# A change to a kernel

A Trainium2 kernel in raw Bass. Each change is traced through the code before it is run; then its result is given, and at the end why.

## The inputs

The reference program's inputs, by name, type and shape:

~~~text
L0_attn_x: float32 [8, 1024, 256]
L0_attn_norm_w: float32 [256]
L0_attn_in_proj_w: float32 [1024, 256]
L0_attn_conv_w: float32 [512, 4]
L0_attn_conv_b: float32 [512]
L0_attn_x_proj_w: float32 [48, 512]
L0_attn_dt_proj_w: float32 [512, 16]
L0_attn_dt_proj_b: float32 [512]
L0_attn_A_log: float32 [512, 16]
L0_attn_D: float32 [512]
L0_attn_out_proj_w: float32 [256, 512]
L0_ffn_gate_w: float32 [16, 256]
L0_ffn_ws_in: float32 [256, 256]
L0_ffn_vs_in: float32 [256, 256]
L0_ffn_ws_out: float32 [256, 256]
L0_ffn_e_win: float32 [16, 256, 128]
L0_ffn_e_vin: float32 [16, 256, 128]
L0_ffn_e_wout: float32 [16, 128, 256]
L0_c: float32 [8, 256]
L0_wmod: float32 [256, 1536]
~~~

## The kernel

This version passes the check below. Parts that the changes do not touch are left out, as marked.

~~~python
from contextlib import ExitStack
import numpy as np
import concourse.bass as bass
from concourse import mybir
F32 = mybir.dt.float32
F16 = mybir.dt.float16
ALU = mybir.AluOpType
ACT = mybir.ActivationFunctionType
AX = mybir.AxisListType
BATCH, SEQ, DM = 8, 1024, 256
DI, NS, CONV, RANK = 512, 16, 4, 16
NE, TOPK, HID = 16, 4, 128
P = 128
CH = 512
NJ = CH // P
NC = BATCH * SEQ // CH
NB = DI // P
NK = DM // P
XD = RANK + 3 * NS
AT_C = RANK + 2 * NS
# ... lines 21 to 28 stand in the diff
    out = []
    for s in range(NS):
        out += [(4 * s - 5.414, ("b_cast", t, s)), (4 * s - 4.944, ("b_evac", t, s))]
# ... lines 32 to 38 stand in the diff
    return out
def prepare_steps(t):
    out = [(0, ("x_load", t))]
    for j in range(NJ):
        out.append((1 + 0.5 * j, ("x_stat", t, j)))
    out += [(3.5, ("x_rstd", t))] + [(4.5 + 0.3 * j, ("x_norm", t, j)) for j in range(NJ)]
    out += [(6.117, ("x_scale", t)), (6.117 + 1, ("x_shift", t))]
    out += [(8 + 0.3 * j, ("h_square", t, j)) for j in range(NJ)]
    out += [(10, ("h_rms", t)), (10.5, ("r_gate", t)), (11.5, ("r_add", t)), (11.6, ("r_store", t))]
    for j in range(NJ):
        out.append((12.5 + 0.4 * j, ("h_scale", t, j)))
    for k in range(NK):
        out += [(14.5 + 2 * k, ("hn_t", t, k)), (14.5 + 0.1 + 2 * k, ("hn_high", t, k)), (14.5 + 0.2 + 2 * k, ("hn_low", t, k))]
    for b in range(NB):
        at = 19.136 + 3.2 * b
        out += [(at, ("xi", t, b)), (at + 0.1, ("xi_center", t, b)), (at + 0.2, ("xi_copy", t, b)),
                (at + 0.3, ("halo", t, b))]
        out += [(at + 1.138 + 0.6 * n, ("tap", t, b, n)) for n in range(CONV - 1)]
        out += [(at + 2.7, ("u_tanh", t, b)), (at + 2.7 + 0.8, ("u", t, b))]
    out += [(34.0, ("xd", t)), (34.0 + 0.5, ("xd_evac", t))]
    out += [(35, ("xd_t", t)), (35.1, ("xd_t_evac", t)), (35.2, ("b_high", t)), (35.3, ("b_low", t))]
    for b in range(NB):
        out += [(41.0 + 0.8 * b, ("dtp", t, b)), (41.0 + 0.2 + 0.8 * b, ("dt_bias", t, b))]
        out += [(SOFT + 3.6 + b, ("delta", t, b)), (SOFT + 4.3 + 1.5 * b, ("du", t, b)),
                (SOFT + 5.8 + 1.5 * b, ("skip", t, b))]
        out += [(SOFT + 7 + 1.5 * b, ("skip_t", t, b)), (SOFT + 7.1 + 1.5 * b, ("skip_evac", t, b))]
    out += [(SOFT + at, (name, t, half)) for at, name, half in ((0, "soft_exp", 0), (1.5, "soft_exp", 1), (3, "soft_ln", 0), (3.01, "soft_ln", 1))]
    return out
def mix_steps(t):
    out = [(-0.9, ("r_load", t))]
    for j in range(NJ):
        at = -0.905 + 1.045 * j
        early = Z_AHEAD if t and j < 2 else 0.0
        out += [(at - early, ("z", t, j)), (at + 0.1 - early, ("z_tanh", t, j)), (at + 0.3 - early, ("z_gate", t, j))]
        out.append((at + (Y_LATE if t else Y_SOON), ("y_gate", t, j)))
        out += [(at + 1.5, ("y_t", t, j)), (at + 1.55, ("y_evac", t, j))]
        out += [(at + 2.205, ("op", t, j)), (at + 2.205 + 0.2, ("op_gate", t, j)), (at + 2.205 + 0.25, ("x1", t, j)), (at + 2.8, ("x1_stat", t, j))]
# ... lines 76 to 80 left out
    first, tick = 12.0, 51.872 / UNITS
    for u in range(UNITS):
        at = first + tick * u
        out += [(at, ("expert_in", t, u)), (at + 0.1, ("e_tanh", t, u)), (at + 0.368, ("e_act", t, u)),
                (at + 0.4, ("e_mul", t, u)), (at + 0.5, ("e_weigh", t, u)),
                (at + 0.685 + tick, ("e_t", t, u)), (at + 0.9 + tick, ("e_evac", t, u)),
                (at + 0.6 + 2 * tick, ("expert_out", t, u))]
        if u % (2 * NPAIR) == 2 * NPAIR - 1:
            out += [(at + 0.65 + 2 * tick, ("out_gate", t, u // (2 * NPAIR))), (at + 0.66 + 2 * tick, ("out_add", t, u // (2 * NPAIR))),
                    (at + 0.67 + 2 * tick, ("out_store", t, u // (2 * NPAIR)))]
# ... lines 91 to 94 left out
SLOT = 4 * NS + 3.236
def schedule(slots, load_mod_p, load_mod_m, first_block):
    out = [(SLOT * t - 0.95, t, 0, ("mod_m_load", t)) for t in load_mod_m]
    out += [(SLOT * t - LEAD_P + 0.5, t, 0, ("mod_p_load", t)) for t in load_mod_p]
    if first_block:
        out.append((SLOT - 2, 0, 0, ("eout_load",)))
        for n in range(NPAIR):
            at = SLOT + 2 + 6.5 * n
            out += [(at - 10, 0, 0, ("ein_load", n)), (at, 0, 0, ("ein_high", n)), (at + 0.6, 0, 0, ("ein_low", n))]
    for t, (s, p, m) in enumerate(slots):
# ... lines 105 to 107 left out
        if p is not None:
            steps += [(at - (LEAD_P0 if t == 0 else LEAD_P), what) for at, what in prepare_steps(t)]
        if m is not None:
            steps += [(at - LEAD_M if t == 0 else at, what) for at, what in mix_steps(t)]
        out += [(SLOT * t + at, t, n, what) for n, (at, what) in enumerate(steps)]
    order = [what for _, _, _, what in sorted(out, key=lambda x: (x[0], x[1], x[2]))]
    placed, done, filled = [], set(), {"wide": [], "narrow": []}
    for what in order:
        if what in done:
            continue
        ring, depth = ("wide", NWIDE) if what[0] in WIDE else ("narrow", NNARROW) if what[0] in NARROW else (None, 0)
# ... lines 119 to 129 left out
SPLIT = [(k, first, second) for k in range(NK) for first, second in ((0, 0), (0, 1), (1, 0))]
# ... lines 131 to 134 left out
def fills(order, names):
    return {what: n for n, what in enumerate(w for w in order if w[0] in names)}
def adaln_block(nc, x, norm_w, in_w, conv_w, conv_b, xproj_w, dt_w, dt_b, a_log, d_skip, out_w,
                gate_w, e_in, e_out, c_t, w_mod, out):
    ctx = ExitStack()
    with ctx:
        def sb(name, shape, dtype=F32):
            return ctx.enter_context(nc.sbuf_tensor(name, shape, dtype))
        def pb(name, shape):
            return ctx.enter_context(nc.psum_tensor(name, shape, F32))
        in_w16 = [sb(f"in_w_{n}", [P, NK, 2 * DI], F16) for n in ("high", "low")]
# ... lines 146 to 149 left out
        dtw_sb = sb("dtw_sb", [NBT, DI])
# ... lines 151 to 155 left out
        dtb_sb = sb("dtb_sb", [P, NB])
        skip_sb = sb("skip_sb", [P, NB])
        a_sb = sb("a_sb", [P, NB, NS])
        ident = sb("ident", [P, P])
        minus_half = sb("minus_half", [P, NJ])
        restart = sb("restart", [P, NJ, NE])
        mod_p = sb("mod_p", [P, 3, DM])
        mod_m = sb("mod_m", [P, 4, DM])
        hnT = [sb(f"hnT_{n}", [P, 2, NK, CH], F16) for n in ("high", "low")]
        xi_pad = sb("xi_pad", [P, 2, CONV - 1 + CH])
        halo_sb = sb("halo_sb", [P, NB, CONV - 1])
        conv = sb("conv", [P, 2, CH])
        r_sb = conv[:, :, :].rearrange("p a (b n) -> p (a b) n", n=DM)
        th_p = sb("th_p", [P, 2, CH])
        u_sb = sb("u_sb", [P, NB, CH])
        x_sb = th_p[:, :, :].rearrange("p a (b n) -> p (a b) n", n=DM)
        xdT = th_p[0:NBT, 1, :]
        delta = sb("delta", [P, 2, NB, CH])
        xd_sb = sb("xd_sb", [P, 2, NJ, XD])
        bT = sb("bT", [NBT, 2, CH], F16)
        du_sb = sb("du_sb", [P, 2, NB, CH])
        y_sb = sb("y_sb", [P, 2, NJ, DI])
        h_sb = u_sb[:, 0:2, :].rearrange("p a (b n) -> p (a b) n", n=DM)
# ... lines 179 to 185 stand in the diff
        zg = sb("zg", [P, 2, DI])
        yT = xi_pad[:, :, 0:CH].rearrange("p a (b n) -> p a b n", n=P)
        x1 = sb("x1", [P, NJ, DM])
        gated = sb("gated", [P, 2, DM])
        h2 = zg[:, :, :].rearrange("p a (b n) -> p (a b) n", n=DM)
        h2T = [sb(f"h2T_{n}", [P, NK, CH], F16) for n in ("high", "low")]
        act = sb("act", [P, 3, 2, HID])
        hidT = sb("hidT", [P, 2, 2, P])
        g_sb = sb("g_sb", [P, NJ, NE])
        rt = [sb(f"rt{n}", [P, NJ, NE]) for n in range(4)]
        rt_small = [sb(f"rt_small{n}", [P, NJ]) for n in range(2)]
        top = sb("top", [P, NJ, 8])
        weigh = sb("weigh", [P, NJ, 2 * NPAIR])
        bn = sb("bn", [P, 2, NJ, 6])
        mv = sb("mv", [P, 2, NJ, 2])
# ... lines 201 to 210 stand in the diff
                "mod_in_p", "mod_in_m", "x_in", "r_out", "r_in", "y_out",
                "x_bn", "x_mv", "x_rstd_tmp", "x_rstd_done", "x_norm_done", "h_made", "h_squared", "h_rms_done",
                "r_gated", "r_made", "h_scaled", "xi_centered", "halo_set", "tapped", "u_tanhed", "u_made",
                "halo_saved", "hn_high_done", "h2_high_done", "xd_t_read", "b_low_done", "soft_abs", "soft_exped", "soft_done", "delta_made", "du_made", "skip_made",
                "x1_bn", "x1_mv", "x1_rstd_done", "x1_normed", "h2_made", "z_tanhed", "z_gated", "y_gated",
                "x1_made", "logit_exped", "router_step", "router_done",
                "e_tanhed", "e_acted", "e_weighed", "expert_out_done", "out_gated", "out_added",
                "exp_done", "scaled_done", "c_scaled", "c_added", "scan_done", "carried", "rows_full", "gathered",
                *(f"{ring}_{what}{n}" for ring, depth in (("wide", NWIDE), ("narrow", NNARROW)) for what in ("full", "free")
                  for n in range(depth)))
        sem = {name: ctx.enter_context(nc.semaphore(name)) for name in SEMS}
        def clear_semaphores():
            engines = (nc.sync, nc.gpsimd, nc.scalar, nc.vector, nc.tensor)
            for n, s in enumerate(sem.values()):
                engines[n % len(engines)].sem_clear(s)
            nc.all_engine_barrier()
        wmod_sb = y_sb[:, :, :, :].rearrange("p a j n -> p (a j n)")[:, 0:NK * 6 * DM]
        wmod_sb = wmod_sb.rearrange("p (k n) -> p k n", k=NK)
        ct_sb = th_p[:, 0, 0:NK * BATCH].rearrange("p (k b) -> p k b", k=NK)
        ct_half = th_p[:, 1, 0:NK * BATCH].rearrange("p (k b) -> p k b", k=NK)
        ct_tanh = conv[:, 0, 0:NK * BATCH].rearrange("p (k b) -> p k b", k=NK)
        mod_row = db_sb[0:BATCH, 0:2, :].rearrange("b j n -> b (j n)")
        mod_row2 = db_sb[0:BATCH, 3, :]
        mod_tmp = db_sb[0:BATCH, 2, :]
        in_raw = states[:, 0:4, :].rearrange("p a n -> p (a n)").rearrange("p (k n) -> p k n", k=NK)
# ... lines 236 to 241 left out
        with nc.Block() as block:
            @block.sync
            def _(sp):
                for dst, src in LOADS:
                    sp.dma_start(dst, src).then_inc(sem["weights_in"], 16)
                sp.wait_ge(sem["mod_made"], 11)
                rows = [mod_row[:, 512 * n:512 * n + 512] for n in range(2)] + [mod_row2]
# ... lines 249 to 252 left out
            def _(pool):
                pool.memset(ident[:, :], 0.0).then_inc(sem["const_made"], 1)
# ... lines 255 to 264 left out
                pool.affine_select(out=ident[:, :], in_=ident[:, :], compare_op=ALU.not_equal, fill=1.0, base=0,
# ... lines 266 to 268 left out
            def _(act_e):
                act_e.wait_ge(sem["weights_in"], 16 * len(LOADS))
                act_e.activation(a_sb[:, :, :], a_sb[:, :, :], ACT.Exp).then_inc(sem["act_made"], 1)
                act_e.activation(ct_tanh, ct_sb, ACT.Tanh, scale=0.5).then_inc(sem["act_made"], 1)
            @block.vector
            def _(v):
                v.wait_ge(sem["weights_in"], 16 * len(LOADS))
                v.tensor_scalar(ct_half, ct_sb, 0.5, None, ALU.mult).then_inc(sem["folded"], 1)
                v.wait_ge(sem["folded"], 1)
                v.wait_ge(sem["act_made"], 2)
                v.scalar_tensor_tensor(ct_half, ct_tanh, 1.0, ct_half, ALU.add, ALU.mult).then_inc(sem["mod_made"], 1)
                for k in range(NK):
                    v.tensor_scalar(in_raw[:, k, :], in_raw[:, k, :], norm_sb[:, k:k + 1], LIFT, ALU.mult, ALU.mult).then_inc(sem["folded"], 1)
                v.tensor_scalar(convw_sb[:, :, :], convw_sb[:, :, :], 0.5 / LIFT, None, ALU.mult).then_inc(sem["folded"], 1)
                v.tensor_scalar(convb_sb[:, :], convb_sb[:, :], 0.5, None, ALU.mult).then_inc(sem["folded"], 1)
                v.tensor_scalar(out_sb[:, :, :], out_sb[:, :, :], 0.5 / LIFT, None, ALU.mult).then_inc(sem["folded"], 1)
                v.tensor_scalar(a_sb[:, :, :], a_sb[:, :, :], -1.0, None, ALU.mult).then_inc(sem["folded"], 1)
                v.tensor_scalar(gate_raw, gate_raw, LIFT, None, ALU.mult).then_inc(sem["folded"], 1)
                v.wait_ge(sem["folded"], NK + 6)
                v.tensor_copy(in_w16[0][:, :, :], in_raw).then_inc(sem["in_split"], 1)
                v.tensor_copy(gate_w16[0][:, :, :], gate_raw).then_inc(sem["in_split"], 1)
                v.wait_ge(sem["in_split"], 2)
                v.tensor_tensor(in_w16[1][:, :, :], in_raw, in_w16[0][:, :, :], ALU.subtract).then_inc(sem["in_split"], 1)
                v.tensor_tensor(gate_w16[1][:, :, :], gate_raw, gate_w16[0][:, :, :], ALU.subtract).then_inc(sem["in_split"], 1)
# ... lines 293 to 299 stand in the diff
                gates = [mod_row[:, 2 * DM:3 * DM], mod_row2[:, DM:2 * DM]]
                for n, g in enumerate(gates):
                    v.tensor_scalar(mod_tmp[:, DM * n:DM * n + DM], g, 0.0, 2.0, ALU.is_ge, ALU.mult).then_inc(sem["mod_made"], 1)
                v.wait_ge(sem["mod_made"], 8)
                v.tensor_scalar(mod_tmp, mod_tmp, 1.0, None, ALU.subtract).then_inc(sem["mod_made"], 1)
                v.wait_ge(sem["mod_made"], 9)
                for n, g in enumerate(gates):
                    v.tensor_tensor(g, g, mod_tmp[:, DM * n:DM * n + DM], ALU.mult).then_inc(sem["folded"], 1)
                v.wait_ge(sem["folded"], NK + 8)
                for n, g in enumerate(gates):
                    v.scalar_tensor_tensor(g, g, 0.25, mod_tmp[:, DM * n:DM * n + DM], ALU.max, ALU.mult).then_inc(sem["mod_made"], 1)
# ... lines 311 to 317 stand in the diff
                last.then_inc(sem["mod_mm"], 1)
        clear_semaphores()
        def run_slots(slots, load_mod_p, load_mod_m, first_block=False):
            order = schedule(slots, load_mod_p, load_mod_m, first_block)
            wide = fills(order, WIDE)
            narrow = fills(order, NARROW)
            def rows_in(load_mod, t):
                return sum(n <= t for n in load_mod)
            def stages_before(t, kind):
                return sum(slots[n][kind] is not None for n in range(t))
            def nS(t):
                return stages_before(t, 0)
            def nP(t):
                return stages_before(t, 1)
            def nM(t):
                return stages_before(t, 2)
            def wide_bank(key):
                return wide_ps[wide[key] % NWIDE][:, :]
            def wide_room(key):
                return sem[f"wide_free{wide[key] % NWIDE}"], wide[key] // NWIDE
            def wide_full(key):
                return sem[f"wide_full{wide[key] % NWIDE}"], wide[key] // NWIDE + 1
            def wide_read(key):
                return sem[f"wide_free{wide[key] % NWIDE}"], wide[key] // NWIDE + 1
            def narrow_bank(key):
                return narrow_ps[narrow[key] % NNARROW][:, :]
            def narrow_room(key):
                return sem[f"narrow_free{narrow[key] % NNARROW}"], narrow[key] // NNARROW
            def narrow_full(key):
                return sem[f"narrow_full{narrow[key] % NNARROW}"], narrow[key] // NNARROW + 1
            def narrow_read(key):
                return sem[f"narrow_free{narrow[key] % NNARROW}"], narrow[key] // NNARROW + 1
# ... lines 350 to 359 left out
            with nc.Block() as block:
# ... lines 361 to 402 left out
                def _(pool):
# ... lines 404 to 423 left out
                    def du(t, b):
                        pool.wait_ge(sem["delta_made"], NB * nP(t) + b + 1)
                        pool.tensor_tensor(du_sb[:, slots[t][1][0], b, :], delta[:, slots[t][1][0], b, :], u_sb[:, b, :], ALU.mult).then_inc(sem["du_made"], 1)
                    def scaled(t, s, b):
# ... lines 428 to 432 left out
                        pool.tensor_tensor(db_sb[:, b, :], du_sb[:, slots[t][0][0], b, :], b_sb[:, s % 2, :], ALU.mult).then_inc(sem["scaled_done"], 1)
                    def c_add(t, s):
# ... lines 435 to 439 left out
                        place = y_sb[:, slots[t][0][0], NJ - 1, :]
                        pool.tensor_tensor(place, place, c_rows[:, n % 2, :], ALU.add).then_inc(sem["c_added"], 1)
                    def y_gate(t, j):
                        pool.wait_ge(*wide_read(("z", t, j)))
                        if nS(t):
                            pool.wait_ge(sem["gathered"], nS(t) * NS * (NJ - 1))
                            pool.wait_ge(sem["c_added"], nS(t) * NS)
                        place = y_sb[:, slots[t][2][0], j, :]
                        pool.tensor_tensor(place, place, zg[:, j % 2, :], ALU.mult).then_inc(sem["y_gated"], 1)
# ... lines 449 to 454 left out
                    def e_weigh(t, u):
                        pool.wait_ge(sem["router_done"], nM(t) + 1)
                        pool.wait_ge(*wide_read(("expert_in", t, u)))
                        place = act[:, u % 3, :, :]
                        pool.tensor_tensor(place, place, weigh[:, tile_of(u), 2 * pair_of(u):2 * pair_of(u) + 2].unsqueeze(2).broadcast_to([P, 2, HID]),
                                           ALU.mult).then_inc(sem["e_weighed"], 1)
                    own = [0]
                    walk({"x_rstd": x_rstd, "h_rms": h_rms, "r_gate": r_gate, "r_add": r_add, "du": du,
                          "scaled": scaled, "c_add": c_add, "y_gate": y_gate, "x1_rstd": x1_rstd, "e_weigh": e_weigh})
                @block.scalar
                def _(ac):
# ... lines 466 to 472 left out
                    def h_scale(t, j):
# ... lines 474 to 476 left out
                        ac.activation(h_sb[:, j, :], h_sb[:, j, :], ACT.Copy, scale=rms[:, 1, j:j + 1]).then_inc(sem["h_scaled"], 1)
                    def hn_high(t, k):
# ... lines 479 to 482 left out
                        ac.activation(hnT[0][:, slots[t][1][0], k, :], narrow_bank(("hn_t", t, k)), ACT.Copy).then_inc(sem["hn_high_done"], 1)
# ... lines 484 to 491 left out
                    def xi_copy(t, b):
# ... lines 493 to 499 left out
                        ac.activation(xi_pad[:, b % 2, CONV - 1:], wide_bank(key), ACT.Copy).then_inc(wide_read(key)[0], 1)
# ... lines 501 to 507 left out
                    def xd_t_evac(t):
                        ac.wait_ge(sem["u_made"], NB * (nP(t) + 1))
                        ac.wait_ge(*narrow_full(("xd_t", t)))
                        ac.activation(xdT, narrow_bank(("xd_t", t))[0:NBT, :], ACT.Copy).then_inc(sem["xd_t_read"], 1)
                    def b_high(t):
                        if nS(t):
                            ac.wait_ge(sem["scaled_done"], NB * NS * nS(t))
                        ac.wait_ge(*narrow_full(("xd_t", t)))
                        ac.activation(bT[:, slots[t][1][0], :], narrow_bank(("xd_t", t))[0:NBT, :], ACT.Copy).then_inc(narrow_read(("xd_t", t))[0], 1)
                    def dt_bias(t, b):
                        key = ("dtp", t, b)
                        ac.wait_ge(*wide_full(key))
                        ac.activation(delta[:, slots[t][1][0], b, :], wide_bank(key), ACT.Identity, bias=dtb_sb[:, b:b + 1]).then_inc(wide_read(key)[0], 1)
                    def soft_exp(t, half):
                        n = 2 * nP(t) + half
                        for b in range(NB):
                            ac.wait_ge(*wide_read(("dtp", t, b)))
                        ac.wait_ge(sem["b_low_done"], nP(t) + 1)
                        place = (th_p, conv)[half][:, :, :]
                        ac.activation(place, delta[:, slots[t][1][0], 2 * half:2 * half + 2, :], ACT.Abs).then_inc(sem["soft_abs"], 1)
                        ac.wait_ge(sem["soft_abs"], n + 1)
                        ac.activation(place, place, ACT.Exp, scale=-1.0).then_inc(sem["soft_exped"], 1)
                    def soft_ln(t, half):
                        ac.wait_ge(sem["soft_exped"], 2 * nP(t) + half + 1)
                        place = (th_p, conv)[half][:, :, :]
                        ac.activation(place, place, ACT.Ln, bias=1.0).then_inc(sem["soft_done"], 1)
                    def b_evac(t, s):
                        ac.wait_ge(sem["scaled_done"], max(0, NB * (NS * nS(t) + s - 1)))
                        ac.wait_ge(*wide_full(("b_cast", t, s)))
                        ac.activation(b_sb[:, s % 2, :], wide_bank(("b_cast", t, s)), ACT.Copy).then_inc(wide_read(("b_cast", t, s))[0], 1)
                    def c_scale(t, s):
# ... lines 539 to 545 stand in the diff
                        ac.activation(u_sb[:, b, :], u_sb[:, b, :], ACT.Copy, scale=skip_sb[:, b:b + 1]).then_inc(sem["skip_made"], 1)
                    def skip_evac(t, b):
                        if slots[t][2] is not None:
                            ac.wait_ge(*narrow_full(("y_t", t, NJ - 1)))
                        ac.wait_ge(*narrow_full(("skip_t", t, b)))
                        ac.activation(y_sb[:, slots[t][1][0], :, b * P:b * P + P],
                                      narrow_bank(("skip_t", t, b)).rearrange("p (j n) -> p j n", j=NJ), ACT.Copy).then_inc(narrow_read(("skip_t", t, b))[0], 1)
                    def exp(t, s, b):
                        n = (NS * nS(t) + s) * NB + b
# ... lines 555 to 561 stand in the diff
                        n = NJ * nM(t) + j
                        ac.wait_ge(*wide_full(key))
                        ac.wait_ge(sem["y_gated"], max(0, n - 1))
                        if nM(t):
                            last = [q for q in range(t) if slots[q][2] is not None][-1]
                            for k in range(NK):
                                ac.wait_ge(*narrow_full(("h2_t", last, k)))
                        ac.activation(zg[:, j % 2, :], wide_bank(key), ACT.Tanh, scale=0.5 / LIFT).then_inc(sem["z_tanhed"], 1)
                    def y_evac(t, j):
                        ac.wait_ge(*narrow_full(("y_t", t, j)))
                        if j >= 2:
                            ac.wait_ge(*wide_full(("op", t, j - 2)))
                        elif nP(t):
                            ac.wait_ge(sem["tapped"], (CONV - 1) * NB * nP(t))
                            ac.wait_ge(sem["halo_saved"], NB * nP(t))
                        ac.activation(yT[:, j % 2, :, :], narrow_bank(("y_t", t, j)).rearrange("p (b n) -> p b n", b=NB), ACT.Copy).then_inc(narrow_read(("y_t", t, j))[0], 1)
                    def h2_high(t, k):
                        ac.wait_ge(*narrow_full(("h2_t", t, k)))
                        if nM(t):
                            last = [n for n in range(t) if slots[n][2] is not None][-1]
                            ac.wait_ge(*wide_full(("expert_in", last, UNITS - 1)))
                            ac.wait_ge(*wide_full(("expert_in", last, UNITS - 2)))
                        ac.activation(h2T[0][:, k, :], narrow_bank(("h2_t", t, k)), ACT.Copy).then_inc(sem["h2_high_done"], 1)
                    def logit_exp(t):
# ... lines 586 to 589 left out
                        ac.activation(g_sb[:, :, :], wide_bank(key)[:, 0:NJ * NE].rearrange("p (j e) -> p j e", j=NJ), ACT.Exp, scale=-1.0 / LIFT).then_inc(wide_read(key)[0], 1)
# ... lines 591 to 601 left out
                    def e_evac(t, u):
# ... lines 603 to 605 left out
                        ac.activation(hidT[:, u % 2, :, :], narrow_bank(("e_t", t, u))[:, 0:2 * P].rearrange("p (e n) -> p e n", e=2), ACT.Copy).then_inc(narrow_read(("e_t", t, u))[0], 1)
                    def ein_high(n):
                        ac.wait_ge(sem[f"ein_in{n % 2}"], 16 * (n // 2 + 1))
                        ac.activation(ein_w16[0][:, :, n, :], ein_raw[n % 2], ACT.Copy, scale=LIFT).then_inc(sem["ein_high_done"], 1)
                    walk({"ein_high": ein_high, "h_square": h_square, "h_scale": h_scale, "hn_high": hn_high, "xi_center": xi_center,
                          "xi_copy": xi_copy, "u_tanh": u_tanh, "xd_t_evac": xd_t_evac, "b_high": b_high, "dt_bias": dt_bias, "soft_exp": soft_exp, "soft_ln": soft_ln,
                          "b_evac": b_evac, "c_scale": c_scale, "skip": skip, "skip_evac": skip_evac, "exp": exp, "z_tanh": z_tanh, "y_evac": y_evac,
                          "h2_high": h2_high, "logit_exp": logit_exp, "e_tanh": e_tanh, "e_evac": e_evac})
                @block.vector
                def _(v):
# ... lines 616 to 636 left out
                    def halo(t, b):
                        n = NB * nP(t) + b
                        par = slots[t][1][0]
# ... lines 640 to 644 left out
                        if par == 0:
# ... lines 646 to 652 left out
                        v.tensor_copy(halo_sb[:, b, :], xi_pad[:, b % 2, CH:CH + CONV - 1]).then_inc(sem["halo_saved"], 1)
                    def tap(t, b, k):
# ... lines 655 to 657 left out
                        place = conv[:, b % 2, :]
                        v.scalar_tensor_tensor(place, xi_pad[:, b % 2, k:k + CH], convw_sb[:, b, k:k + 1], place, ALU.mult, ALU.add).then_inc(sem["tapped"], 1)
# ... lines 660 to 666 left out
                    def xd_evac(t):
                        key = ("xd", t)
                        v.wait_ge(*wide_full(key))
                        v.tensor_copy(xd_sb[:, slots[t][1][0], :, :], wide_bank(key)[:, 0:NJ * XD].rearrange("p (j n) -> p j n", j=NJ)).then_inc(wide_read(key)[0], 1)
                    def delta_(t, b):
                        n = NB * nP(t) + b
                        v.wait_ge(sem["soft_done"], 2 * nP(t) + b // 2 + 1)
                        place = delta[:, slots[t][1][0], b, :]
                        v.scalar_tensor_tensor(place, place, 0.0, soft_place(b), ALU.max, ALU.add).then_inc(sem["delta_made"], 1)
                    def hn_low(t, k):
                        v.wait_ge(sem["hn_high_done"], NK * nP(t) + k + 1)
                        par = slots[t][1][0]
                        v.tensor_tensor(hnT[1][:, par, k, :], narrow_bank(("hn_t", t, k)), hnT[0][:, par, k, :], ALU.subtract).then_inc(narrow_read(("hn_t", t, k))[0], 1)
                    def h2_low(t, k):
                        v.wait_ge(sem["h2_high_done"], NK * nM(t) + k + 1)
                        v.tensor_tensor(h2T[1][:, k, :], narrow_bank(("h2_t", t, k)), h2T[0][:, k, :], ALU.subtract).then_inc(narrow_read(("h2_t", t, k))[0], 1)
                    def b_low(t):
                        v.wait_ge(sem["xd_t_read"], nP(t) + 1)
                        v.wait_ge(*narrow_read(("xd_t", t)))
                        place = bT[32:NBT, slots[t][1][0], :]
                        v.tensor_tensor(place, xdT[32:NBT, :], place, ALU.subtract).then_inc(sem["b_low_done"], 1)
                    def scan(t, s, b):
                        n = (NS * nS(t) + s) * NB + b
                        par = slots[t][0][0]
                        v.wait_ge(sem["exp_done"], n + 1)
                        v.wait_ge(sem["scaled_done"], n + 1)
                        v.wait_ge(sem["rows_full"], max(0, (n // NB - 1) * NJ))
                        v.wait_ge(sem["carried"], carries(n // NB - 2))
                        first = 0.0
# ... lines 696 to 702 stand in the diff
                        return sum(max(0, min(NS, step + 1 - NS * nS(t))) for t in halves)
                    def carry_(t, s):
                        if slots[t][0][0] == 1:
                            return
                        n = NS * nS(t) + s
                        v.wait_ge(sem["scan_done"], NB * (n + 1))
                        at = n % 2 * NB
                        v.tensor_copy(carry[:, s, :], states[:, at:at + NB, CH - 1]).then_inc(sem["carried"], 1)
                    def gather(t, s, j):
                        step = NS * nS(t) + s
                        par = slots[t][0][0]
                        v.wait_ge(sem["rows_full"], NJ * step + j + 1)
                        v.wait_ge(sem["gathered"], max(0, (NJ - 1) * (step - 1) + j + 1))
# ... lines 716 to 722 stand in the diff
                        v.wait_ge(sem["z_tanhed"], NJ * nM(t) + j + 1)
                        place = zg[:, j % 2, :]
                        v.scalar_tensor_tensor(place, place, 1.0, wide_bank(key), ALU.add, ALU.mult).then_inc(wide_read(key)[0], 1)
                    def op_gate(t, j):
                        key = ("op", t, j)
                        v.wait_ge(*wide_full(key))
                        v.wait_ge(sem["mod_in_m"], 16 * rows_in(load_mod_m, t))
                        v.wait_ge(sem["x1_made"], max(0, NJ * nM(t) + j - 1))
                        v.tensor_tensor(gated[:, j % 2, :], wide_bank(key)[:, 0:DM], mod_m[:, 0, :], ALU.mult).then_inc(wide_read(key)[0], 1)
                    def x1_(t, j):
                        v.wait_ge(*wide_read(("op", t, j)))
                        v.wait_ge(sem["r_in"], 16 * (nM(t) + 1))
                        v.tensor_tensor(x1[:, j, :], x1[:, j, :], gated[:, j % 2, :], ALU.add).then_inc(sem["x1_made"], 1)
                    def x1_stat(t, j):
                        v.wait_ge(sem["x1_made"], NJ * nM(t) + j + 1)
                        if nM(t):
                            v.wait_ge(sem["x1_normed"], NJ * nM(t))
                        v.bn_stats(bn[:, 1, j, :], x1[:, j, :]).then_inc(sem["x1_bn"], 1)
                        v.wait_ge(sem["x1_bn"], NJ * nM(t) + j + 1)
                        v.bn_aggr(mv[:, 1, j, :], bn[:, 1, j, :]).then_inc(sem["x1_mv"], 1)
                    def x1_norm(t, j):
                        v.wait_ge(sem["x1_rstd_done"], nM(t) + 1)
                        v.wait_ge(sem["y_gated"], NJ * (nM(t) + 1))
# ... lines 746 to 789 left out
                    def e_act(t, u):
                        key = ("expert_in", t, u)
                        v.wait_ge(sem["e_tanhed"], UNITS * nM(t) + u + 1)
                        place = act[:, u % 3, :, :]
                        hin = wide_bank(key).rearrange("p (e a h) -> p e a h", e=2, a=2)[:, :, 0, :]
                        v.scalar_tensor_tensor(place, place, 1.0, hin, ALU.add, ALU.mult).then_inc(sem["e_acted"], 1)
                    def e_mul(t, u):
                        key = ("expert_in", t, u)
                        v.wait_ge(sem["e_acted"], UNITS * nM(t) + u + 1)
                        place = act[:, u % 3, :, :]
                        vin = wide_bank(key).rearrange("p (e a h) -> p e a h", e=2, a=2)[:, :, 1, :]
                        v.tensor_tensor(place, place, vin, ALU.mult).then_inc(wide_read(key)[0], 1)
# ... lines 802 to 806 left out
                    def out_add(t, q):
                        v.wait_ge(sem["out_gated"], 2 * nM(t) + q + 1)
                        place = x1[:, 2 * q:2 * q + 2, :]
                        v.tensor_tensor(place, place, gated[:, :, :], ALU.add).then_inc(sem["out_added"], 1)
# ... lines 811 to 815 left out
                    walk({"ein_low": ein_low, "x_stat": x_stat, "x_norm": x_norm, "x_scale": x_scale, "x_shift": x_shift, "halo": halo, "tap": tap,
                          "u": u, "xd_evac": xd_evac, "delta": delta_, "hn_low": hn_low, "h2_low": h2_low, "b_low": b_low, "scan": scan, "carry": carry_, "gather": gather,
# ... lines 818 to 821 left out
                def _(pe):
                    def hn_t(t, k):
                        pe.wait_ge(sem["h_scaled"], NJ * (nP(t) + 1))
                        pe.wait_ge(*narrow_room(("hn_t", t, k)))
                        for n in range(NJ):
                            last = pe.transpose(narrow_bank(("hn_t", t, k))[:, n * P:n * P + P], h_sb[:, n, k * P:k * P + P], ident[:, :])
                        last.then_inc(narrow_full(("hn_t", t, k))[0], 1)
                    def xi(t, b):
# ... lines 830 to 832 left out
                        for n, (k, w, h) in enumerate(SPLIT):
# ... lines 834 to 844 left out
                        last.then_inc(wide_full(key)[0], 1)
                    def xd_t(t):
                        pe.wait_ge(*wide_read(("xd", t)))
                        pe.wait_ge(*narrow_room(("xd_t", t)))
                        for n in range(NJ):
                            last = pe.transpose(narrow_bank(("xd_t", t))[0:NBT, n * P:n * P + P], xd_sb[:, slots[t][1][0], n, 0:NBT], ident[:, :])
                        last.then_inc(narrow_full(("xd_t", t))[0], 1)
                    def dtp(t, b):
                        key = ("dtp", t, b)
                        pe.wait_ge(sem["xd_t_read"], nP(t) + 1)
                        pe.wait_ge(*wide_room(key))
                        pe.matmul(wide_bank(key), dtw_sb[:, b * P:b * P + P], xdT, start=True, stop=True).then_inc(wide_full(key)[0], 1)
                    def skip_t(t, b):
                        pe.wait_ge(sem["skip_made"], NB * nP(t) + b + 1)
                        pe.wait_ge(*narrow_room(("skip_t", t, b)))
                        for n in range(NJ):
                            last = pe.transpose(narrow_bank(("skip_t", t, b))[:, n * P:n * P + P], u_sb[:, b, n * P:n * P + P], ident[:, :])
                        last.then_inc(narrow_full(("skip_t", t, b))[0], 1)
                    def b_cast(t, s):
                        key = ("b_cast", t, s)
                        if nP(t):
                            pe.wait_ge(sem["b_low_done"], nP(t))
                        pe.wait_ge(*wide_room(key))
                        pe.matmul(wide_bank(key), select[:, s:s + 1].broadcast_to([NBT, P]), bT[:, slots[t][0][0], :], start=True, stop=True).then_inc(wide_full(key)[0], 1)
# ... lines 869 to 880 stand in the diff
                        pe.wait_ge(*wide_room(key))
                        for n, (k, h, w) in enumerate(SPLIT):
                            last = pe.matmul(wide_bank(key), hnT[h][:, slots[t][2][0], k, j * P:j * P + P], in_w16[w][:, k, DI:2 * DI],
                                             start=(n == 0), stop=(n == len(SPLIT) - 1))
                        last.then_inc(wide_full(key)[0], 1)
                    def y_t(t, j):
                        pe.wait_ge(sem["y_gated"], NJ * nM(t) + j + 1)
                        pe.wait_ge(*narrow_room(("y_t", t, j)))
                        for n in range(NB):
                            last = pe.transpose(narrow_bank(("y_t", t, j))[:, n * P:n * P + P], y_sb[:, slots[t][2][0], j, n * P:n * P + P], ident[:, :])
                        last.then_inc(narrow_full(("y_t", t, j))[0], 1)
                    def op(t, j):
                        key = ("op", t, j)
                        pe.wait_ge(*narrow_read(("y_t", t, j)))
                        pe.wait_ge(*wide_room(key))
                        for b in range(NB):
                            last = pe.matmul(wide_bank(key)[:, 0:DM], yT[:, j % 2, b, :], out_sb[:, b, :], start=(b == 0), stop=(b == NB - 1))
                        last.then_inc(wide_full(key)[0], 1)
                    def h2_t(t, k):
                        pe.wait_ge(sem["h2_made"], 2 * (nM(t) + 1))
                        pe.wait_ge(*narrow_room(("h2_t", t, k)))
                        for n in range(NJ):
                            last = pe.transpose(narrow_bank(("h2_t", t, k))[:, n * P:n * P + P], h2[:, n, k * P:k * P + P], ident[:, :])
                        last.then_inc(narrow_full(("h2_t", t, k))[0], 1)
                    def logit(t):
# ... lines 906 to 908 left out
                        for j in range(NJ):
                            for n, (k, h, w) in enumerate(SPLIT):
# ... lines 911 to 913 left out
                    def expert_in(t, u):
# ... lines 915 to 917 left out
                        for n, (k, h, w) in enumerate(SPLIT):
# ... lines 919 to 921 left out
                    def e_t(t, u):
                        pe.wait_ge(sem["e_weighed"], UNITS * nM(t) + u + 1)
                        pe.wait_ge(*narrow_room(("e_t", t, u)))
                        for n in range(2):
                            last = pe.transpose(narrow_bank(("e_t", t, u))[:, n * P:n * P + P], act[:, u % 3, n, :], ident[:, :])
                        last.then_inc(narrow_full(("e_t", t, u))[0], 1)
                    def expert_out(t, u):
                        pe.wait_ge(*narrow_read(("e_t", t, u)))
                        first = u % (2 * NPAIR) == 0
                        if first:
                            pe.wait_ge(sem["out_gated"], 2 * nM(t) + u // (2 * NPAIR))
                        for n in range(2):
                            last = pe.matmul(moe_ps[:, u % 2, :], hidT[:, u % 2, n, :], eout_sb[:, 2 * pair_of(u) + n, :],
                                             start=first and n == 0, stop=pair_of(u) == NPAIR - 1 and n == 1, skip_group_check=True)
# ... lines 936 to 944 left out
        with nc.Fori(0, BATCH // 2 - 1) as i:
            run_slots(full(0, 4 * i) + full(1, 4 * i), {0: 2 * i + 1, 2: 2 * i + 2}, {0: 2 * i, 2: 2 * i + 1})
        run_slots(full(0, NC - 4) + [((1, NC - 1), None, (0, NC - 2)), (None, None, (1, NC - 1))],
                  {0: BATCH - 1}, {0: BATCH - 2, 2: BATCH - 1})
_INS = ("x", "norm_w", "in_w", "conv_w", "conv_b", "xproj_w", "dt_w", "dt_b", "a_log", "d_skip", "out_w",
        "gate_w", "e_in", "e_out", "c_t", "w_mod")
def kernel(L0_attn_x, L0_attn_norm_w, L0_attn_in_proj_w, L0_attn_conv_w, L0_attn_conv_b, L0_attn_x_proj_w,
# ... lines 952 to 967 left out
    dt_w = np.zeros((NBT, DI), a["L0_attn_dt_proj_w"].dtype)
# ... lines 969 to 997 left out
    return np.ascontiguousarray(got.transpose(0, 2, 1, 3)).reshape(BATCH, SEQ, DM)
~~~

## The check

Each version is built for the chip and then run in the instruction-level simulator with its race detector on. The run must end, and the outputs must be finite and agree with the reference within bounds. A version can fail by a data race, a semaphore race, a deadlock, NaN or inf, wrong values, a read of memory that it has not written, or a refusal by the build. The simulator fills memory that was never written with NaN and refuses most reads of bytes that still belong to an earlier tile.

## Change 1, to the kernel above

~~~diff
--- before.py
+++ after.py
@@ -21,8 +21,8 @@
 NBT = RANK + 2 * NS
 LIFT = 64.0
 NPAIR = NE // 2 + 1
-NDA = 4
-NWIDE, NNARROW = 3, 2
+NDA = 2
+NWIDE, NNARROW = 3, 1
 UNITS = NPAIR * NJ
 EPS = 1e-5
 def scan_steps(t):
@@ -32,7 +32,7 @@
         for b in range(NB):
             out += [(4 * s - 3.49 + b, ("scaled", t, s, b)), (4 * s - 2.24 + b, ("exp", t, s, b)), (4 * s + b + 0.2, ("scan", t, s, b))]
         for j in range(NJ):
-            at = 4 * s + 4.114 + 0.725 * j
+            at = 4 * s + 4.114 + j
             out += [(at + 0.11, ("rows", t, s, j)), (at + 0.156, ("gather", t, s, j))] if j < NJ - 1 else \
                    [(at + 0.11, ("rows", t, s, j)), (at + 0.145, ("c_scale", t, s)), (at + 0.892, ("c_add", t, s))]
         out.append((4 * s + 3.25, ("carry", t, s)))
@@ -179,7 +179,6 @@
         square = conv[:, 0, 0:DM]
         b_sb = sb("b_sb", [P, 2, CH])
         db_sb = sb("db_sb", [P, NB, CH])
-        da_sb = sb("da_sb", [P, NDA, CH])
         states = sb("states", [P, 2 * NB, CH])
         c_rows = sb("c_rows", [P, 2, DI])
         carry = sb("carry", [P, NS, NB])
@@ -201,10 +200,11 @@
         rstd = sb("rstd", [P, 2, 2, NJ])
         ssq = sb("ssq", [P, NJ])
         rms = sb("rms", [P, 2, NJ])
-        rows_ps = [pb(f"rows_ps{n}", [P, DI]) for n in range(2)]
+        rows_ps = pb("rows_ps", [P, DI])
         wide_ps = [pb(f"wide_ps{n}", [P, 512]) for n in range(NWIDE)]
         narrow_ps = [pb(f"narrow_ps{n}", [P, 512]) for n in range(NNARROW)]
         moe_ps = pb("moe_ps", [P, 2, DM])
+        da_ps = [pb(f"da_ps{n}", [P, CH]) for n in range(NDA)]
         mod_dram = nc.dram_tensor("mod_dram", (BATCH, 6, DM), F32, kind="Internal").ap()
         r_dram = nc.dram_tensor("r_dram", (NC, P, NJ * DM), F32, kind="Internal").ap()
         SEMS = ("weights_in", "ein_in0", "ein_in1", "ein_high_done", "ein_low_done", "eout_in", "in_split", "const_made", "act_made", "folded", "mod_mm", "mod_made", "mod_stored",
@@ -293,7 +293,7 @@
                 v.wait_ge(sem["mod_mm"], 1)
                 v.tensor_copy(mod_row[:, 0:512], wide_ps[0][0:BATCH, :]).then_inc(sem["mod_made"], 1)
                 v.tensor_copy(mod_row[:, 512:1024], wide_ps[1][0:BATCH, :]).then_inc(sem["mod_made"], 1)
-                v.tensor_copy(mod_row2, rows_ps[0][0:BATCH, :]).then_inc(sem["mod_made"], 1)
+                v.tensor_copy(mod_row2, rows_ps[0:BATCH, :]).then_inc(sem["mod_made"], 1)
                 v.wait_ge(sem["mod_made"], 4)
                 v.tensor_scalar(mod_row[:, DM:2 * DM], mod_row[:, DM:2 * DM], 1.0, None, ALU.add).then_inc(sem["mod_made"], 1)
                 v.tensor_scalar(mod_row2[:, 0:DM], mod_row2[:, 0:DM], 1.0, None, ALU.add).then_inc(sem["mod_made"], 1)
@@ -311,7 +311,7 @@
             @block.tensor
             def _(pe):
                 pe.wait_ge(sem["mod_made"], 1)
-                for n, bank in enumerate((wide_ps[0], wide_ps[1], rows_ps[0])):
+                for n, bank in enumerate((wide_ps[0], wide_ps[1], rows_ps)):
                     for k in range(NK):
                         last = pe.matmul(bank[0:BATCH, :], ct_half[:, k, :], wmod_sb[:, k, 512 * n:512 * n + 512],
                                          start=(k == 0), stop=(k == NK - 1))
@@ -539,7 +539,7 @@
                         n = NS * nS(t) + s
                         ac.wait_ge(sem["rows_full"], NJ * (n + 1))
                         ac.wait_ge(sem["c_added"], max(0, n - 1))
-                        ac.activation(c_rows[:, n % 2, :], rows_ps[1][:, :], ACT.Copy,
+                        ac.activation(c_rows[:, n % 2, :], rows_ps[:, :], ACT.Copy,
                                       scale=xd_sb[:, slots[t][0][0], NJ - 1, AT_C + s:AT_C + s + 1]).then_inc(sem["c_scaled"], 1)
                     def skip(t, b):
                         ac.wait_ge(sem["du_made"], NB * nP(t) + b + 1)
@@ -555,7 +555,7 @@
                         if nP(t):
                             ac.wait_ge(sem["delta_made"], NB * nP(t))
                         ac.wait_ge(sem["scan_done"], max(0, n - NDA + 1))
-                        ac.activation(da_sb[:, n % NDA, :], delta[:, slots[t][0][0], b, :], ACT.Exp,
+                        ac.activation(da_ps[n % NDA][:, :], delta[:, slots[t][0][0], b, :], ACT.Exp,
                                       scale=a_sb[:, b, s:s + 1]).then_inc(sem["exp_done"], 1)
                     def z_tanh(t, j):
                         key = ("z", t, j)
@@ -696,7 +696,7 @@
                         if par == 1:
                             first = carry[:, s, b:b + 1]
                             v.wait_ge(sem["carried"], carries(NS * nS(t) - 1))
-                        v.tensor_tensor_scan(states[:, n % (2 * NB), :], da_sb[:, n % NDA, :], db_sb[:, b, :], first,
+                        v.tensor_tensor_scan(states[:, n % (2 * NB), :], da_ps[n % NDA][:, :], db_sb[:, b, :], first,
                                              ALU.mult, ALU.add).then_inc(sem["scan_done"], 1)
                     def carries(step):
                         halves = (t for t in range(len(slots)) if slots[t][0] is not None and slots[t][0][0] == 0)
@@ -716,7 +716,7 @@
                         if s == 0 and t > 0 and slots[t - 1][1] is not None:
                             v.wait_ge(*narrow_read(("skip_t", t - 1, NB - 1)))
                         place = y_sb[:, par, j, :]
-                        v.scalar_tensor_tensor(place, rows_ps[j % 2][:, :], xd_sb[:, par, j, AT_C + s:AT_C + s + 1], place,
+                        v.scalar_tensor_tensor(place, rows_ps[:, :], xd_sb[:, par, j, AT_C + s:AT_C + s + 1], place,
                                                ALU.mult, ALU.add).then_inc(sem["gathered"], 1)
                     def z_gate(t, j):
                         key = ("z", t, j)
@@ -869,12 +869,12 @@
                     def rows(t, s, j):
                         step = NS * nS(t) + s
                         pe.wait_ge(sem["scan_done"], (step + 1) * NB)
-                        if j == 1:
+                        if j == 0:
                             pe.wait_ge(sem["c_scaled"], step)
                         else:
-                            pe.wait_ge(sem["gathered"], max(0, (NJ - 1) * step + (0, 0, 1, 2)[j]))
+                            pe.wait_ge(sem["gathered"], (NJ - 1) * step + j)
                         for b in range(NB):
-                            last = pe.transpose(rows_ps[j % 2][:, b * P:b * P + P], states[:, step % 2 * NB + b, j * P:j * P + P], ident[:, :])
+                            last = pe.transpose(rows_ps[:, b * P:b * P + P], states[:, step % 2 * NB + b, j * P:j * P + P], ident[:, :])
                         last.then_inc(sem["rows_full"], 1)
                     def z(t, j):
                         key = ("z", t, j)
~~~

### Trace

1. The diff in order.
 - Constants: `NDA` 4→2, `NNARROW` 2→1. The narrow ring loses a bank and its `narrow_full1`/`narrow_free1` semaphores.
 - `scan_steps`: the spacing of `rows`, `gather`, `c_scale` and `c_add` goes from 0.725 to 1.
 - `da_sb` is removed from SBUF.
 - `rows_ps` becomes one tensor. `da_ps` adds `NDA` PSUM tensors [P, 512].
 - Setup: the third modulation bank is `rows_ps` instead of `rows_ps[0]`, in the matmul and in the copy.
 - `c_scale` reads `rows_ps`.
 - `exp` writes `da_ps[n % NDA]`. `scan` reads it.
 - `gather` reads the single `rows_ps`.
 - `rows`: j=0 waits on `c_scaled`, the others on `gathered`, all into one bank.

2. PSUM space. Before: rows 2, wide 3, narrow 2, moe 1 = 8 banks. After: rows 1, wide 3, narrow 1, moe 1, da 2 = 8. Each [P, 512] fp32 tensor is 2048 bytes, one bank. SBUF only shrinks, by 4·512·4 = 8192 bytes per partition. It fits.

3. Legality. `exp` is a ScalarE write of fp32 to PSUM, which is a 4-byte dtype and allowed. `tensor_tensor_scan` has `da_ps` in PSUM and `db_sb` in SBUF, with output `states` in SBUF. The Trainium skill's PSUM page allows VectorE at most one tensor input from PSUM, and there is one. `carry` is a pointer scalar in SBUF. All start at partition 0.

4. Setup use of `rows_ps`. The matmul writes `bank[0:BATCH, :]` and `v.wait_ge(sem["mod_mm"], 1)` precedes the copy. TensorE matmuls complete in order, so the single increment on the last covers all three banks. Each bank is its own tensor, so no collision arises there.

5. Is the single rows bank overwritten early? Take step 0. j=0 waits `c_scaled` >= 0. Gather 0 waits `rows_full` >= 1. rows j=1 waits `gathered` >= 1, j=2 waits 2, j=3 waits 3. `c_scale` waits `rows_full` >= 4 and reads j=3's data. Step 1, j=0 waits `c_scaled` >= 1, the read of j=3. Step 15: j=1 waits 3·15+1 = 46, which is gather (15,0). The chain alternates strictly between writer and reader, so neither an overwrite nor a bank conflict is possible.

6. Do those waits fit the walk order? For step s the times are rows 4s+4.224+j, gather 4s+4.270+j, c_scale 4s+7.259, and next rows j=0 at 4s+8.224. Every wait of `rows` points at an earlier entry. Scan (s+2,0) at 4s+8.2 needs `rows_full` >= 4(s+1), issued at 4s+7.224. The order agrees.

7. Data safety of `da_ps`. exp n waits `scan_done` >= n - 2 + 1 = n-1, so scans 0..n-2 are complete. Bank n%2 was last read by scan n-2. Scan n-1 may still read the other bank. Scan n waits `exp_done` >= n+1. For n=2: exp 2 waits 1, meaning scan 0 has finished. The bytes and banks are safe.

8. Does that wait fit the walk order? exp(s,b) is placed at 4s-2.24+b. With four buffers it waited for scan n-4, at 4s+b-3.8, which is earlier. With two it waits for scan n-2, at 4s+b-2+0.2 = 4s+b-1.8, which lies 0.44 after the exp itself. From the third exp of a slot on, each exp therefore holds the ScalarE stream until a scan that comes later in the order. The question is whether some VectorE entry ahead of that scan needs a ScalarE entry behind that exp.

9. b_evac sits at 4s-4.944, inside such a window: exp(s-1,1) is at 4s-5.24 and its awaited scan (s-2,3) at 4s-4.8. That scan needs `scaled` of step s-2, which used the earlier b_evac(s-2). This one makes no direct cycle.

10. Expert steps. `e_tanh` is at +0.1 and `e_act` at +0.368, only 0.268 apart, so a pair can fall inside a 0.44 window. `UNITS` = 9·4 = 36, so `tick` = 51.872/36 = 1.4409. Unit u=4 starts at 12+5.7636 = 17.7636, giving e_tanh(4) at 17.8636 and e_act(4) at 18.1316. exp(5,0) is at 20-2.24 = 17.76, and scan(4,2) at 16+2+0.2 = 18.2. For a slot t >= 1 the mix steps carry no lead, and scan and mix share `SLOT * t`.

11. Follow the queues for that slot, counting from its own first scan. exp(5,0) has n = 20 and waits `scan_done` >= 19, that is, scan 18 = (4,2). ScalarE stands there, with e_tanh(4) behind it. VectorE has `e_act(4)` at 18.1316 ahead of scan(4,2) at 18.2, and it runs `v.wait_ge(sem["e_tanhed"], UNITS * nM(t) + u + 1)`. `e_tanh` is in ScalarE's walk table and has not been issued. So ScalarE waits for scan 18, VectorE waits for e_tanh 4, and neither can move. `nS(t)*NS` shifts the counts of exp and scan alike and does not change the cycle.

12. Could the left-out part of `schedule` break this? Its visible state tracks fills of the wide and narrow rings. Between 17.76 and 18.2 the printed wide fills are expert_in(4) itself at 17.7636, and b_cast(6) only at 18.586, so nothing visible would force e_tanh(4) ahead of exp(5,0). The hidden lines are not guessed at.

13. Other units repeat it. u=13: e_tanh 30.8316, e_act 31.0996; exp(8,2) at 31.76 is too late, but exp(8,1) is at 30.76 and its scan (7,3) at 31.2, so the pair is enclosed again. u=29 gives 53.886 and 54.154 within exp(14,0) at 53.76 and scan(13,2) at 54.2. A single reordering would have to rescue each of them.

14. Narrow ring with depth 1. `narrow_room` and `narrow_full` use `// NNARROW`, so the counts follow the ring. Whether a fill is always placed behind the earlier reader rests on left-out lines. It remains open and is not needed for the finding.

15. Weighing. The rows bank and the da banks are well guarded against races. The halved da depth makes exp wait for a scan placed later, and e_tanh/e_act falls between them, which closes a cycle independent of timing. The forecast is a deadlock in the first block with expert work beside scans, at slot t=1 at the latest.

Verdict before the run: it deadlocks (chance of passing: 8 in 100).

### Result

The version deadlocked.

~~~text
DeadlockException: Deadlock detected!
simulate(): machine quiescent with 16 timeline(s) still parked — deadlock:
  Core 0: DVE waits for ACT, ACT waits for DVE.
  The program has branches, so an instruction said to be still to come may never run.
  Core 0: DVE is stuck at I-1574 (TensorCopy, kernel.py:653): wide_free1 (Sem176) is 6 and must be >= 7. ACT I-942 (Activation, kernel.py:500) would add 1, but comes 4 instructions after I-935, where ACT is stuck; 179 more instructions would add to it.
  Core 0: ACT is stuck at I-935 (Activation, kernel.py:558): scan_done (Sem168) is 21 and must be >= 22. DVE I-1579 (TensorScalarPtr, kernel.py:699) would add 1, but comes 3 instructions after I-1574, where DVE is stuck; 490 more ins
~~~

## Trying a fix

Step 8 found it: `exp` n=23, (5,3), at 20.76 needs `scan_done` 22, scan (5,1) at 21.2; `halo` needs the `xi_copy` behind that `exp`. Each `exp` must follow scan n-2. Likewise spacing 1 puts `c_add` 15 at 68.006, past `SLOT`, likely behind the `y_gate` needing it.

~~~diff
--- before.py
+++ after.py
@@ -31,7 +31,7 @@
         out += [(4 * s - 5.414, ("b_cast", t, s)), (4 * s - 4.944, ("b_evac", t, s))]
         for b in range(NB):
-            out += [(4 * s - 3.49 + b, ("scaled", t, s, b)), (4 * s - 2.24 + b, ("exp", t, s, b)), (4 * s + b + 0.2, ("scan", t, s, b))]
+            out += [(4 * s - 3.49 + b, ("scaled", t, s, b)), (4 * s - 1.7 + b, ("exp", t, s, b)), (4 * s + b + 0.2, ("scan", t, s, b))]
         for j in range(NJ):
-            at = 4 * s + 4.114 + j
+            at = 4 * s + 4.114 + 0.725 * j
             out += [(at + 0.11, ("rows", t, s, j)), (at + 0.156, ("gather", t, s, j))] if j < NJ - 1 else \
                    [(at + 0.11, ("rows", t, s, j)), (at + 0.145, ("c_scale", t, s)), (at + 0.892, ("c_add", t, s))]
~~~

`exp` at 4s+b-1.7 follows scan n-2 at 4s+b-1.8 and precedes its own scan at 4s+b+0.2. Spacing 0.725 puts the last `c_add` at 67.181, before `SLOT` at 67.236, and each `rows` still follows the preceding `gather`. Eight banks and all counts stay. The narrow ring of depth 1, whose placement rests on left-out lines, is the main risk of a second deadlock that the first one hid. Chance of passing: 68 in 100.

The patched version passed the check.

The run confirms that the two edits together pass; the patched version was not run on a chip. Moving `exp` cures the cycle, and the da banks and single rows bank stay. That each `exp` must follow scan n-2 is stricter than needed: an `exp` placed earlier blocks for good only where VectorE work up to that scan depends on ScalarE work behind the `exp`. The second edit takes back the spacing of 1. Its reason, the place of `y_gate`, was a guess, since `Y_LATE` is on a left-out line, and neither edit was tested alone, so a fault in that spacing is not proven.

## Why change 1 failed

An in-order stream must not wait for an entry whose predecessors need its own later entries. The rule comes from the code and the message. Before the change `NDA = 4` made `exp` wait for scan n-4, placed 1.56 earlier than the `exp` itself. The skill pages give both engines strict FIFO queues, so a chip would hang too.

The trace in hindsight. Steps 8 and 11 decided it, and both hold: the first gives the mechanism, the second the kind of cycle. The pair that the message names differs from the one in steps 10 and 11. That pair recounts correctly, but was not reached, because the stop came earlier. The trace never tested the `prepare_steps` pairs against the window. Step 12 likewise lists the wide fills without `xi`, `xd` and `dtp`, whose places rest on `LEAD_P` on a left-out line, so its list is not established. The patched version lacks the `e_act` cycle too, since exp(5,0) moves to 18.3, behind scan(4,2) at 18.2. Steps 12 and 14 left open what rested on left-out lines. The patched version keeps `NNARROW` at 1 and passes, so that depth does not deadlock there. Step 6 compared the wider spacing only within a slot, not with the entries of the next one.

To carry over. When a buffer ring between two in-order streams gets shallower, recompute where each producer's awaited release stands in the schedule. If it stands later than the producer, check whether any entry of the consumer's stream up to that release depends, directly or through another engine, on an entry behind the producer.
